# A change to a kernel

A Trainium2 kernel in raw Bass. Each change is traced through the code before it is run; then its result is given, and at the end why.

## The inputs

The reference program's inputs, by name, type and shape:

~~~text
x: float32 [8, 64, 256, 256]
L0_conv_gn_w: float32 [64]
L0_conv_gn_b: float32 [64]
L0_conv_gate_w: float32 [64, 64]
L0_conv_gate_b: float32 [64]
L0_conv_upd_w: float32 [64, 64]
L0_conv_upd_b: float32 [64]
L1_conv_norm1_w: float32 [64]
L1_conv_norm1_b: float32 [64]
L1_conv_fgn1_w: float32 [64, 2, 3, 3]
L1_conv_fgn1_b: float32 [64]
L1_conv_fgn2_w: float32 [1152, 64, 1, 1]
L1_conv_fgn2_b: float32 [1152]
L1_conv_norm2_w: float32 [64]
L1_conv_norm2_b: float32 [64]
L1_conv_ffn1_w: float32 [128, 64, 1, 1]
L1_conv_ffn1_b: float32 [128]
L1_conv_ffn2_w: float32 [64, 128, 1, 1]
L1_conv_ffn2_b: float32 [64]
~~~

## The kernel

This version passes the check below. Parts that the changes do not touch are left out, as marked.

~~~python
import numpy as np
import concourse.bass as bass
from concourse import mybir
from contextlib import ExitStack
FP32 = mybir.dt.float32
BF16 = mybir.dt.bfloat16
I32 = mybir.dt.int32
ALU = mybir.AluOpType
ACT = mybir.ActivationFunctionType
AX = mybir.AxisListType
C = 64
S = 256
HW = S * S
P = 128
KW = S // 2 + 1
GROUPS = 8
TAPS = 9
PW = KW + 2
TILE = 170
TILES = 10
CHUNK = TILE * TILES
CHUNKS = -(-S * PW // CHUNK)
# ... lines 23 to 26 left out
SPAN = ROWS * S
BLK = 512
BLKS = SPAN // BLK
NCH = S // ROWS
LNJ = SPAN // P
PACK = 2 * LNJ
PI = float(np.pi)
PI_BELOW = 3.1415925
class Memory:
    def __init__(self, nc, stack):
        self.nc, self.stack = nc, stack
    def sb(self, name, shape, dt=FP32):
        return self.stack.enter_context(self.nc.sbuf_tensor(name, shape, dt))
    def ps(self, name, shape):
        return self.stack.enter_context(self.nc.psum_tensor(name, shape, FP32))
    def sem(self, name):
        return self.stack.enter_context(self.nc.semaphore(name))
    def sems(self, name, n=2):
        return [self.sem(f"{name}_{i}") for i in range(n)]
def group_norm_statistics(nc, x_pairs, n_pairs, cst, d_scale, d_shift):
# ... lines 47 to 49 left out
    with ExitStack() as stack:
# ... lines 51 to 71 left out
        result_ready, stored = m.sem("st_result_ready"), m.sem("st_stored")
        view = x_pairs.rearrange("a p (n f) -> a n p f", f=span)
        with nc.Block() as block:
            @block.sync
            def _(sp):
                sp.dma_start(group_avg[:, :], cst["group_avg"]).then_inc(consts, 16)
                for half in range(2):
                    rows = slice(half * C, half * C + C)
                    sp.dma_start(wb[rows, 0:1], cst["gn_w"]).then_inc(consts, 16)
                    sp.dma_start(wb[rows, 1:2], cst["gn_b"]).then_inc(consts, 16)
# ... lines 82 to 87 left out
                sp.dma_start(d_scale, scale[:, :]).then_inc(stored, 16)
                sp.dma_start(d_shift, shift[:, :]).then_inc(stored, 16)
                sp.wait_ge(stored, 32)
            @block.vector
            def _(dve):
                n = [0]
                def link(ins):
                    n[0] += 1
                    ins.then_inc(step, 1)
# ... lines 97 to 100 left out
                with dve.Fori(0, chunks // 2) as i:
                    for s in range(2):
                        dve.wait_ge(loaded[s], i * 16 + 16)
                        for k in range(per):
                            ins = dve.bn_stats(stats[:, bass.ds(i * (2 * per) + (s * per + k), 1), :],
                                               x_in[s][:, k * BLK:(k + 1) * BLK])
                        ins.then_inc(counted[s], 1)
# ... lines 108 to 110 left out
                for a in range(n_pairs):
                    ins = dve.bn_aggr(mv[:, a, :], stats[:, a * each:(a + 1) * each, :])
                link(ins)
# ... lines 114 to 117 left out
                link(dve.tensor_tensor(std[:, :], mv[:, :, 0], mean_g[:, :], ALU.subtract))
                link(dve.tensor_tensor(std[:, :], std[:, :], std[:, :], ALU.mult))
                dve.tensor_tensor(var_c[:, :], std[:, :], mv[:, :, 1], ALU.add).then_inc(dev_ready, 1)
# ... lines 121 to 124 left out
                dve.tensor_scalar(shift[:, :], shift[:, :], -1.0, wb[:, 1:2], ALU.mult, ALU.add).then_inc(result_ready, 2)
# ... lines 126 to 137 left out
def load_layer_norm_constants(eng, cst, center, var_pack, spread, sem):
    eng.dma_start(center[:, :], cst["center"]).then_inc(sem, 16)
    eng.dma_start(var_pack[:, :, :], cst["var_pack"]).then_inc(sem, 16)
    for part in range(3):
        eng.dma_start(spread[part * PACK:part * PACK + PACK, :, :], cst["spread"]).then_inc(sem, 16)
def spreadable_reciprocals(dve, k, std, rstd, parts, middle, part_step, rstd_done):
# ... lines 144 to 147 left out
    dve.tensor_tensor(rstd[:, :], rstd[:, :], parts[0:PACK, :], ALU.subtract).then_inc(part_step, 1)
# ... lines 149 to 152 left out
    dve.tensor_tensor(parts[2 * PACK:3 * PACK, :], rstd[:, :], middle[:, :], ALU.subtract).then_inc(rstd_done, 1)
def gated_scan_layer(nc, x_pairs, n_pairs, cst, d_scale, d_shift, d_y, d_xn):
    with ExitStack() as stack:
        m = Memory(nc, stack)
        x_in = [m.sb(f"sc_x{s}", [P, SPAN]) for s in range(2)]
        gate = [m.sb(f"sc_gate{s}", [P, S, ROWS + 1]) for s in range(2)]
# ... lines 159 to 161 left out
        feed = m.sb("sc_feed", [P, S, ROWS + 1])
        down = [m.sb(f"sc_down{s}", [P, S, ROWS + 1]) for s in range(2)]
# ... lines 164 to 200 left out
        def schedule(eng, start_pair, front, middle, back, tail, lag=2):
            with eng.Fori(0, n_pairs) as a:
                def run(stage, i, position):
                    n = i * 2 + position
                    stage(a, n, position % 2, a * NCH + n, a * half + i + position // 2)
                def step(i, s, complete):
                    run(front, i, s)
                    run(middle, i, s - 1)
                    if complete:
                        run(back, i, s - lag)
                    run(tail, i, s - 1)
                start_pair(a)
                run(front, 0, 0)
                step(0, 1, False)
                for i in range(1, lag - 1):
                    for s in range(2):
                        step(i, s, i * 2 + s >= lag)
                with eng.Fori(lag - 1, half) as i:
                    for s in range(2):
                        step(i, s, True)
                run(middle, half, -1)
                run(back, half, -lag)
                run(tail, half, -1)
                for chunk in range(1 - lag, 0):
                    run(back, half, chunk)
        def nothing(*_):
            pass
        cols = lambda t, b: t[:, b * BLK:(b + 1) * BLK]
        row = lambda t, r: t[:, r * S:(r + 1) * S]
        by_row = lambda t: t[:, :, 1:].rearrange("p w r -> p r w")
        flat = lambda t: t[:, :, :].rearrange("p w r -> p (w r)")
        rows = lambda t: t.rearrange("p (r w) -> p r w", w=S)
        per_blk = BLK // S
# ... lines 234 to 237 left out
        with nc.Block() as block:
            @block.sync
            def _(sp):
# ... lines 241 to 244 left out
                for h in range(2):
                    r = slice(h * C, h * C + C)
# ... lines 247 to 254 left out
                schedule(sp, nothing, front, nothing, nothing, nothing)
# ... lines 256 to 259 left out
            def _(pe):
# ... lines 261 to 263 left out
                for signal in (var_mm, spread_mm, gate_mm, upd_mm):
                    pe.sem_inc(signal, 1)
                def start_pair(a):
                    pe.wait_ge(folded, a + 1)
                    pe.wait_ge(gates_done, a * (NCH * BLKS) + 2)
                    for j in range(2):
                        ins = pe.matmul(ps_gate[0][:, j:j + 1], w_raw[:, j, :], shift_a[:, :], start=True, stop=True)
                    ins.then_inc(bias_mm, 1)
# ... lines 272 to 288 left out
                def variance(a, n, s, k, ks):
                    pe.wait_ge(squared, k * BLKS + (BLKS + 2))
                    for j in range(LNJ):
                        ins = pe.matmul(ps_var[0:PACK, 0:P], var_pack[:, j, :], square[:, j * P:(j + 1) * P],
                                        start=(j == 0), stop=(j == LNJ - 1))
                    ins.then_inc(var_mm, 1)
                def back(a, n, s, k, ks):
                    pe.wait_ge(rstd_done, k + 2)
                    per = BLK // P
                    for b in range(BLKS):
                        pe.wait_ge(normed, k * BLKS + (b + 1))
                        for j in range(per):
                            ins = pe.matmul(ps_spread[b % 2][:, j * P:(j + 1) * P], spread[:, b * per + j, :], parts[:, :],
                                            start=True, stop=True)
                        ins.then_inc(spread_mm, 1)
                schedule(pe, start_pair, front, centre, back, variance)
            @block.scalar
            def _(act):
# ... lines 307 to 313 left out
                def front(a, n, s, k, ks):
                    act.wait_ge(down_done, k + 1)
                    act.wait_ge(fed, k + 1)
                    for b in range(BLKS):
                        act.wait_ge(gate_mm, k * BLKS + (b + 2))
                        act.activation(by_row(gate[s])[:, b * per_blk:(b + 1) * per_blk, :], rows(ps_gate[b % 2][:, :]),
# ... lines 320 to 342 left out
                schedule(act, start_pair, front, squares, back, deviation, lag=3)
            @block.gpsimd
            def _(pool):
# ... lines 346 to 349 left out
                def front(a, n, s, k, ks):
                    pool.wait_ge(scanned, k + 2)
                    pool.wait_ge(down_done, k + 2)
                    pool.tensor_tensor(by_row(feed), rows(keep[s][:, :]), rows(across[:, :]), ALU.mult).then_inc(fed, 1)
# ... lines 354 to 356 left out
                    pool.tensor_tensor(rows(y[s][:, :]), rows(x_in[s][:, :]), by_row(down[s]), ALU.add).then_inc(y_done, 1)
                schedule(pool, nothing, front, nothing, nothing, nothing)
            @block.vector
            def _(dve):
# ... lines 361 to 367 left out
                for signal in (rstd_done, scanned, fold_step):
                    dve.sem_inc(signal, 1)
# ... lines 370 to 373 left out
                def start_pair(a):
# ... lines 375 to 388 left out
                    dve.tensor_tensor(bias[:, :], b_raw[:, :], ps_gate[0][:, 0:2], ALU.add).then_inc(fold_step, 1)
                    dve.wait_ge(fold_step, a * 3 + 4)
                    dve.tensor_scalar(neg_bias[:, :], bias[:, 0:1], -1.0, None, ALU.mult).then_inc(bias_ready, 1)
                def front(a, n, s, k, ks):
                    for b in range(BLKS):
# ... lines 394 to 397 left out
                        dve.scalar_tensor_tensor(cols(drive, b), ps_upd[b % 2][:, :], bias[:, 1:2], cols(keep[s], b),
                                                 ALU.add, ALU.mult).then_inc(driven, 1)
                    dve.wait_ge(driven, k * BLKS + (BLKS + 2))
                    dve.wait_ge(fed, k + 2)
                    for r in range(ROWS):
                        ins = dve.tensor_tensor_scan(row(across, r), gate[s][:, :, r + 1], row(drive, r), 0.0,
                                                     ALU.mult, ALU.add)
                    ins.then_inc(scanned, 1)
                def height_scan(a, n, s, k, ks):
# ... lines 407 to 411 left out
                    dve.tensor_tensor_scan(flat(down[s]), flat(gate[s]), flat(feed), 0.0, ALU.mult,
                                           ALU.add).then_inc(down_done, 1)
# ... lines 414 to 439 left out
def constant_tables():
    n = np.arange(S)
    q = np.arange(P)
    ang = 2.0 * np.pi * np.outer(n, n[:KW]) / S
# ... lines 444 to 447 left out
    full = 2.0 * np.pi * np.outer(n, n) / S
    inverse_h = np.stack([np.cos(full), -np.sin(full), np.sin(full)], 1) / 16.0
    kw = np.arange(P)
    part = 2.0 * np.pi * np.outer(kw, n) / S
    twice = np.where(kw == 0, 1.0, 2.0)[:, None]
    from_re = twice * np.cos(part)
    from_im = -twice * np.sin(part)
# ... lines 455 to 464 left out
    tables = {
        "forward": tiles(forward), "inverse_h": tiles(inverse_h), "inverse_w": inverse_w,
# ... lines 467 to 470 left out
    return {k: np.ascontiguousarray(exact(v), dtype=np.float32) for k, v in tables.items()}
BATCH = 8
LOAD = 4
SIGN = -2 ** 31
def forward_spectrum(nc, d_xn, n_images, cst, d_mp):
    n_batches = n_images * C // BATCH
    with ExitStack() as stack:
        m = Memory(nc, stack)
        x_in = [m.sb(f"fs_x{s}", [P, 2, LOAD, S]) for s in range(2)]
        forward = m.sb("fs_forward", [P, 2, 3, 2 * KW])
        by_col = [m.sb(f"fs_by_col{s}", [P, 2, 2 * KW]) for s in range(2)]
        mirrored = [m.sb(f"fs_mirrored{s}", [P, 2, 2, P]) for s in range(2)]
        spec = [m.sb(f"fs_spec{s}", [P, BATCH, 2, 2 * KW]) for s in range(2)]
        work_a = m.sb("fs_work_a", [P, BATCH * 2, KW])
        work_b = m.sb("fs_work_b", [P, BATCH * 2, KW])
        work_c = m.sb("fs_work_c", [P, BATCH * 2, KW])
        mag = [m.sb(f"fs_mag{s}", [P, BATCH, 2, PW]) for s in range(2)]
        phase = [m.sb(f"fs_phase{s}", [P, BATCH, 2, PW]) for s in range(2)]
        tail = FLAT_IN - (S + 1) * PW
# ... lines 490 to 502 left out
        mag_done, stored = m.sem("fs_mag_done"), m.sems("fs_stored")
        x_v = d_xn.rearrange("(b g l) (t p) w -> b g t p l w", g=BATCH // LOAD, l=LOAD, p=P)
        rows_v = d_mp[:, :, PW:PW + S * PW].rearrange("g (n l) (t p w) -> g n t p l w", l=BATCH, p=P, w=PW)
        border_v = d_mp.rearrange("g (n q) f -> (g n) q f", q=C)
        n_border = 2 * n_images
        def re_im(s):
            flat = spec[s][:, :, :, :].rearrange("p c t f -> p (c t) f")
            return flat[:, :, 0:KW], flat[:, :, KW:2 * KW]
        def inner(tile_):
            return tile_[:, :, :, :].rearrange("p c t f -> p (c t) f")[:, :, 1:1 + KW]
        def schedule(eng, batch):
            batch(0, 0, None)
            with eng.Fori(0, n_batches // 2 - 1) as i:
                batch(i * 2 + 1, 1, (i * 2, 0, i))
                batch(i * 2 + 2, 0, (i * 2 + 1, 1, i))
            i = n_batches // 2 - 1
            batch(i * 2 + 1, 1, (i * 2, 0, i))
        last = (n_batches - 1, 1, n_batches // 2 - 1)
        with nc.Block() as block:
            @block.sync
            def _(sp):
                sp.dma_start(forward[:, :, :, :], cst["forward"]).then_inc(consts, 16)
                sp.wait_ge(zeroed, 1)
                with sp.Fori(0, n_border) as j:
                    sp.dma_start(border_v[j, :, 0:PW], zeros[0:C, 0:PW]).then_inc(border, 16)
                    sp.dma_start(border_v[j, :, (S + 1) * PW:FLAT_IN], zeros[0:C, :]).then_inc(border, 16)
                with sp.Fori(0, n_batches) as b:
                    for g in range(2):
                        sp.wait_ge(col_mm, b * BATCH + (g + 1) * LOAD)
# ... lines 532 to 535 left out
            def _(pe):
# ... lines 537 to 539 left out
                def along_height(b, c):
                    k = b * BATCH + c
                    if c % LOAD == 0:
                        pe.wait_ge(x_loaded[c // LOAD], b * 32 + 32)
                    pe.wait_ge(col_copied, k + 1)
                    pe.wait_ge(col_mirrored, k + 1)
                    for wt in range(2):
                        for t in range(2):
                            ins = pe.matmul(ps_col[c % 2][:, wt, 0:2 * KW],
                                            x_in[c // LOAD][:, t, c % LOAD, wt * P:wt * P + P],
                                            forward[:, t, 0, :], start=(t == 0), stop=(t == 1))
                    ins.then_inc(col_mm, 1)
                def along_width(k, c):
# ... lines 553 to 556 left out
                    for kt in range(2):
                        for wt in range(2):
                            for ri in range(2):
                                left = z[:, wt, ri * KW:ri * KW + P] if kt == 0 else mirrored[c % 2][:, wt, ri, :]
                                ins = pe.matmul(ps_spec[c % 2][:, kt, 0:2 * KW], left,
                                                forward[:, wt, 0 if ri == 0 else 1 + kt, :],
                                                start=(wt == 0 and ri == 0), stop=(wt == 1 and ri == 1))
                    ins.then_inc(spec_mm, 1)
# ... lines 565 to 569 left out
                schedule(pe, batch)
                along_width(n_batches * BATCH - 1, BATCH - 1)
            @block.scalar
            def _(act):
                act.sem_inc(col_copied, 2)
                act.sem_inc(spec_copied, 2)
                for s in range(2):
                    act.sem_inc(stored[s], 16)
                act.wait_ge(zeroed, 2)
                def copy_columns(k, c):
                    act.wait_ge(col_mm, k + (BATCH + 1))
                    act.wait_ge(spec_mm, k + 1)
                    act.activation(by_col[c % 2][:, :, :], ps_col[c % 2][:, :, 0:2 * KW], ACT.Copy).then_inc(col_copied, 1)
                def copy_spectrum(k, c, s, n):
# ... lines 584 to 586 left out
                    act.activation(spec[s][:, c, :, :], ps_spec[c % 2][:, :, 0:2 * KW], ACT.Identity,
                                   bias=tiny[:, 1:2]).then_inc(spec_copied, 1)
                def polar(step, n, s, ns):
                    re, im = re_im(s)
                    if step == 0:
                        act.wait_ge(spec_copied, n * BATCH + (BATCH + 2))
                        act.wait_ge(phase_done, n + 1)
                        act.activation(work_a[:, :, :], re, ACT.Square)
                        act.activation(work_b[:, :, :], im, ACT.Square).then_inc(squared, 1)
# ... lines 596 to 604 left out
                    elif step == 4:
                        act.wait_ge(rooted, n + 1)
                        act.wait_ge(stored[s], ns * 64 + 16)
# ... lines 608 to 612 left out
                    elif step == 7:
                        act.wait_ge(mag_done, n + 1)
                        act.wait_ge(phase_done, n + 2)
                        for g, plane in enumerate((mag[s], phase[s])):
                            for t in range(2):
                                act.dma_start(rows_v[g, n, t, :, :, :], plane[:, :, t, :]).then_inc(stored[s], 16)
# ... lines 619 to 625 left out
                schedule(act, batch)
# ... lines 627 to 629 left out
                for s in range(2):
                    act.wait_ge(stored[s], n_batches // 2 * 64 + 16)
            @block.gpsimd
            def _(pool):
# ... lines 634 to 639 left out
                def polar(n, s):
                    pool.wait_ge(squared, n + 1)
                    pool.tensor_tensor(work_a[:, :, :], work_a[:, :, :], work_b[:, :, :], ALU.add).then_inc(summed, 1)
# ... lines 643 to 648 left out
            def _(dve):
# ... lines 650 to 652 left out
                def mirror(k, c):
                    dve.wait_ge(col_copied, k + 3)
                    dve.wait_ge(spec_mm, k + 1)
                    for ri in range(2):
                        first = ri * KW
                        ins = dve.tensor_copy(mirrored[c % 2][:, :, ri, :],
                                              by_col[c % 2][:, :, first + 1:first + KW][:, :, ::-1])
                    ins.then_inc(col_mirrored, 1)
                def polar(step, n, s, ns):
                    re, im = re_im(s)
                    if step == 2:
                        dve.wait_ge(spec_copied, n * BATCH + (BATCH + 2))
                        dve.wait_ge(phase_done, n + 1)
                        dve.tensor_scalar(work_c[:, :, :].bitcast(I32), re.bitcast(I32), 2 ** 31 - 1, None,
# ... lines 667 to 669 left out
                        dve.scalar_tensor_tensor(work_a[:, :, :], work_c[:, :, :], 1e-18, work_b[:, :, :],
                                                 ALU.max, ALU.add).then_inc(divisor, 1)
                    elif step == 3:
                        dve.wait_ge(divisor, n + 1)
                        dve.tensor_scalar(work_c[:, :, :], re, 0.0, PI, ALU.is_lt, ALU.mult).then_inc(half_turn, 1)
                        dve.wait_ge(half_turn, n * 2 + 1)
                        c_int = work_c[:, :, :].bitcast(I32)
                        dve.scalar_tensor_tensor(c_int, im.bitcast(I32), SIGN, c_int,
                                                 ALU.bitwise_and, ALU.bitwise_or).then_inc(half_turn, 1)
                    elif step == 6:
                        dve.wait_ge(angle, n + 1)
                        b_int = work_b[:, :, :].bitcast(I32)
                        dve.scalar_tensor_tensor(b_int, re.bitcast(I32), SIGN, b_int,
# ... lines 683 to 685 left out
                        dve.wait_ge(stored[s], ns * 64 + 16)
                        dve.scalar_tensor_tensor(inner(phase[s]), work_b[:, :, :], 2.0, work_c[:, :, :],
                                                 ALU.mult, ALU.add).then_inc(phase_done, 1)
# ... lines 689 to 693 left out
                schedule(dve, batch)
                for c in range(BATCH):
                    polar(c, *last)
def dynamic_filter(nc, d_mp, n_images, cst, d_f):
# ... lines 698 to 703 left out
    with ExitStack() as stack:
# ... lines 705 to 730 left out
        trig_done, result_done, stored = m.sem("df_trig_done"), m.sem("df_result_done"), m.sem("df_stored")
        tile_of = lambda n, it, t: n * TILES + it * 2 + t
        at = lambda it, t: it * (2 * TILE) + t * TILE
        logits = lambda t: ps_logit[t][:, :, 0:T3]
        def schedule(eng, tile_step, between, after):
            def chunk(n, first=False, left=2):
                for it in range(STEPS):
                    steps_left = left * STEPS + STEPS - 1 - it
                    for t in range(2):
                        tile_step(n, it, t, steps_left)
                    after(n, it, left)
                    if not first:
                        between(n - 1, it)
            chunk(0, first=True)
            with eng.Fori(1, N - 2) as n:
                chunk(n)
            chunk(N - 2, left=1)
            chunk(N - 1, left=0)
            for it in range(STEPS):
                between(N - 1, it)
        def nothing(*_):
            pass
        with nc.Block() as block:
            @block.sync
            def _(sp):
# ... lines 756 to 762 left out
                sp.sem_inc(stored, 16)
# ... lines 764 to 769 left out
                def store(n):
                    sp.wait_ge(result_done, n + 2)
                    sp.wait_ge(stored, n * 32 + 16)
                    for g in range(2):
                        sp.dma_start(d_f[g, bass.ds(n // CHUNKS * C, C), bass.ds(n % CHUNKS * CHUNK, CHUNK)],
                                     turned[g * C:g * C + C, :]).then_inc(stored, 16)
# ... lines 776 to 779 left out
                with sp.Fori(1, N - 3) as n:
                    sp.wait_ge(window_used, n * TILES + (TILES + 2))
                    load(n + 3)
                    store(n - 1)
                with sp.Fori(N - 3, N + 1) as n:
                    store(n - 1)
                sp.wait_ge(stored, N * 32 + 16)
            @block.tensor
            def _(pe):
# ... lines 789 to 791 left out
                def convolve(n, it, t):
# ... lines 793 to 795 left out
                    for shift in range(t * 6, t * 6 + 6):
                        window = n % 3 * WIN + at(it, 0) + (shift // 4 * PW + shift % 4)
                        ins = pe.matmul(ps_conv[:, 0:TILE], conv_w[:, shift // 4, shift % 4, :, :],
                                        plane[:, bass.ds(window, TILE, 2)], start=(shift == 0), stop=(shift == 11))
                    if t == 1:
                        ins.then_inc(conv_mm, 1)
                def tile_step(n, it, t, steps_left):
# ... lines 803 to 805 left out
                    for tap in range(TAPS):
                        ins = pe.matmul(ps_logit[t][:, tap // 3, tap % 3 * TILE:tap % 3 * TILE + TILE],
                                        filter_w[:, tap, :], hidden[:, bass.ds(n % 2 * CHUNK + at(it, t), TILE)],
                                        start=(tap % 3 == 0), stop=False, skip_group_check=True)
                    ins.then_inc(logit_mm, 1)
# ... lines 811 to 813 left out
                    for b in range(3):
                        ins = pe.matmul(ps_logit[t][:, b, 0:T3], neg_identity[:, :],
                                        largest[t][:, :].unsqueeze(1).to_broadcast([P, 3, TILE]),
                                        start=False, stop=True, skip_group_check=True)
                    ins.then_inc(shifted, 1)
# ... lines 819 to 821 left out
                schedule(pe, tile_step, nothing, nothing)
            @block.scalar
            def _(act):
# ... lines 825 to 828 left out
                def copy_conv(n, it):
                    act.wait_ge(conv_mm, n * STEPS + (it + 1))
                    for odd in range(2):
                        act.activation(hidden[0:C, bass.ds(n % 2 * CHUNK + (it * (2 * TILE) + odd), TILE, 2)],
                                       ps_conv[odd * C:odd * C + C, 0:TILE],
                                       ACT.Identity, bias=conv_b[odd * C:odd * C + C, 0:1]).then_inc(conv_copied, 1)
# ... lines 835 to 845 left out
                def between(n, it):
# ... lines 847 to 854 left out
                    elif it == 2:
                        act.wait_ge(filtered, n + 1)
                        act.activation(turned[0:C, :], turned[C:P, :], ACT.Abs).then_inc(quarter_step, 1)
                        act.activation(sums[C:P, 1, bass.ds(base, CHUNK)], sums[0:C, 1, bass.ds(base, CHUNK)],
                                       ACT.Copy).then_inc(trig_done, 1)
# ... lines 860 to 876 left out
                act.preload_act_table_set("natural_log_exp_and_others")
                schedule(act, tile_step, between, after)
            @block.gpsimd
            def _(pool):
                pool.memset(hidden[C:C + 1, :], 1.0).then_inc(ones_set, 1)
                pool.sem_inc(sum_done, 2)
                def tile_step(n, it, t, steps_left):
                    T = tile_of(n, it, t)
                    w, acc = terms[t], partial[t]
                    pool.wait_ge(exped, T + 3)
                    pool.wait_ge(sum_done, T + 1)
                    pool.tensor_tensor(acc[:, 0, :, :], w[:, 0, 0:4, :], w[:, 0, 4:8, :], ALU.add).then_inc(sum_step, 1)
                    pool.wait_ge(sum_step, T * 3 + 1)
                    pool.wait_ge(halved, T + 1)
                    pool.tensor_tensor(acc[:, :, 0:2, :], acc[:, :, 0:2, :], acc[:, :, 2:4, :], ALU.add).then_inc(sum_step, 1)
                    pool.wait_ge(sum_step, T * 3 + 2)
                    pool.tensor_tensor(acc[:, :, 0, :], acc[:, :, 0, :], acc[:, :, 1, :], ALU.add).then_inc(sum_step, 1)
                    pool.wait_ge(result_done, n)
                    pool.wait_ge(sum_step, T * 3 + 3)
                    pool.tensor_tensor(sums[:, :, bass.ds(n % 2 * CHUNK + at(it, t), TILE)], acc[:, :, 0, :],
                                       w[:, :, 8, :], ALU.add).then_inc(sum_done, 1)
                schedule(pool, tile_step, nothing, nothing)
            @block.vector
            def _(dve):
                dve.sem_inc(window_used, 2)
                dve.sem_inc(divided, 1)
                dve.sem_inc(result_done, 1)
                dve.memset(quarter[0:C, 0:1], PI / 2)
                dve.memset(quarter[0:C, 1:2], -1.0)
                dve.memset(quarter[C:P, 0:1], 0.0)
                dve.memset(quarter[C:P, 1:2], 1.0).then_inc(prepared, 1)
                dve.wait_ge(consts, 7 * 16)
                dve.tensor_copy(neg_identity[:, :], neg_identity32[:, :])
                for row in range(3):
                    dve.memset(conv_w[:, row, 3, 0, :], 0.0)
                    dve.memset(conv_w[:, row, 0, 1, :], 0.0)
                    for tap in range(3):
                        for odd in range(2):
                            ins = dve.tensor_scalar(conv_w[:, row, tap + odd, odd, :], group_of[:, :],
                                                    conv_taps[:, row * 3 + tap:row * 3 + tap + 1], None, ALU.mult)
                ins.then_inc(prepared, 1)
                def find_max(T, t):
                    dve.wait_ge(logit_mm, T + 1)
                    dve.tensor_reduce(largest[t][:, :], logits(t).rearrange("p b (c q) -> p q b c", q=TILE),
                                      AX.XY, ALU.max).then_inc(max_done, 1)
                def tile_step(n, it, t, steps_left):
                    T = tile_of(n, it, t)
                    if steps_left or not t:
                        find_max(T + 1, 1 - t)
                    first = plane[:, bass.ds(n % 3 * WIN + at(it, t), TILE)]
                    window = bass.AP(tensor=first.tensor, offset=first.offset,
                                     ap=[list(first.ap[0]), [PW, 3], [1, 3], [1, TILE]])
                    w = terms[t]
                    dve.wait_ge(sum_done, T + 1)
                    dve.wait_ge(exped, T + 3)
                    dve.tensor_tensor(w[:, 1, :, :].rearrange("p (a b) q -> p a b q", a=3),
                                      w[:, 0, :, :].rearrange("p (a b) q -> p a b q", a=3), window,
                                      ALU.mult).then_inc(window_used, 1)
                    dve.wait_ge(window_used, T + 3)
                    dve.tensor_tensor(partial[t][:, 1, :, :], w[:, 1, 0:4, :], w[:, 1, 4:8, :], ALU.add).then_inc(halved, 1)
                def between(n, it):
                    base = n % 2 * CHUNK
                    whole = sums[:, 1, bass.ds(base, CHUNK)]
                    if it == 1:
                        dve.wait_ge(inverted, n + 1)
                        dve.tensor_tensor(whole, whole, sums[:, 0, bass.ds(base, CHUNK)], ALU.mult).then_inc(divided, 1)
                        dve.wait_ge(stored, n * 32 + 16)
                        dve.wait_ge(divided, n + 2)
                        dve.tensor_scalar(turned[C:P, :], sums[C:P, 1, bass.ds(base, CHUNK)], PI_BELOW, -PI_BELOW,
                                          ALU.min, ALU.max).then_inc(filtered, 1)
                    elif it == STEPS - 1:
                        dve.wait_ge(trig_done, n * 2 + 2)
                        dve.tensor_tensor(turned[:, :], turned[:, :], whole, ALU.mult).then_inc(result_done, 1)
                find_max(0, 0)
                schedule(dve, tile_step, between, nothing)
def inverse_spectrum(nc, d_f, n_images, cst, d_x):
    n_batches = n_images * C // LOAD
    with ExitStack() as stack:
        m = Memory(nc, stack)
        f_re = [m.sb(f"is_f_re{s}", [P, 2, LOAD, KW]) for s in range(2)]
# ... lines 957 to 962 stand in the diff
        ps_re = m.ps("is_ps_re", [P, LOAD, S])
        ps_im = m.ps("is_ps_im", [P, LOAD, S])
# ... lines 965 to 970 stand in the diff
        def schedule(eng, real, imaginary, image_of):
            real(0, 0, 0)
            with eng.Fori(0, n_batches // 2 - 1) as i:
                for s in range(2):
                    imaginary(i * 2 + s, s, i)
                    real(i * 2 + (s + 1), 1 - s, i + s)
                    image_of(i * 2 + s, s, i)
            i = n_batches // 2 - 1
            imaginary(i * 2, 0, i)
            real(i * 2 + 1, 1, i)
            image_of(i * 2, 0, i)
            imaginary(i * 2 + 1, 1, i)
            image_of(i * 2 + 1, 1, i)
        def nothing(*_):
            pass
        with nc.Block() as block:
            @block.sync
            def _(sp):
                sp.dma_start(inverse_h[:, :, :, :], cst["inverse_h"]).then_inc(consts, 16)
                sp.dma_start(inverse_w[:, :, :], cst["inverse_w"]).then_inc(consts, 16)
                for s in range(2):
                    sp.sem_inc(loaded[s], 16)
                def load(n, s, ns):
                    sp.wait_ge(im_mm, n * 2 + 2)
                    sp.wait_ge(loaded[s], ns * 64 + 16)
                    for g, part in enumerate((f_re, f_im)):
                        for t in range(2):
                            sp.dma_start(part[s][:, t, :, :], f_v[g, n, t, :, :, 0:KW]).then_inc(loaded[s], 16)
                schedule(sp, load, nothing, nothing)
            @block.tensor
            def _(pe):
                pe.sem_inc(im_mm, 4)
                pe.wait_ge(consts, 32)
                def along_height(n, s, out, tables, copied, signal):
# ... lines 1005 to 1014 stand in the diff
                    pe.wait_ge(loaded[s], ns * 64 + 80)
                    along_height(n, s, ps_re, (0, 1), re_copied, re_mm)
                def imaginary_part(n, s, ns):
                    pe.wait_ge(fixed, n + 1)
                    along_height(n, s, ps_im, (2, 0), im_copied, im_mm)
                def along_width(n, s, ns):
                    for c in range(LOAD):
                        pe.wait_ge(re_copied, n * 2 + (c // 2 + 3))
                        pe.wait_ge(im_copied, n * 2 + (c // 2 + 3))
                        pe.wait_ge(x_copied, n * LOAD + (c + 1))
                        for t in range(2):
                            for ri, part in enumerate((col_re, col_im)):
                                ins = pe.matmul(ps_x[:, c, t, :], part[s][:, c, t * P:t * P + P], inverse_w[:, ri, :],
                                                start=(ri == 0), stop=(ri == 1))
                        ins.then_inc(x_mm, 1)
# ... lines 1030 to 1069 stand in the diff
        m = Memory(nc, stack)
        y = [m.sb(f"ff_y{s}", [P, SPAN]) for s in range(2)]
        x = [m.sb(f"ff_x{s}", [P, SPAN]) for s in range(2)]
        x1 = [m.sb(f"ff_x1{s}", [P, SPAN]) for s in range(2)]
        result = [m.sb(f"ff_result{s}", [P, SPAN]) for s in range(2)]
        square = m.sb("ff_square", [P, SPAN])
        centered = [m.sb(f"ff_centered{s}", [P, SPAN]) for s in range(2)]
        normed = [m.sb(f"ff_normed{i}", [P, BLK]) for i in range(2)]
        hidden = [m.sb(f"ff_hidden{i}", [P, 2, BLK]) for i in range(2)]
        std, rstd = m.sb("ff_std", [PACK, P]), m.sb("ff_rstd", [PACK, P])
        center = m.sb("ff_center", [P, P])
        var_pack = m.sb("ff_var_pack", [P, LNJ, PACK])
        spread32 = m.sb("ff_spread32", [3 * PACK, LNJ, P])
        spread = m.sb("ff_spread", [3 * PACK, LNJ, P], BF16)
        parts = m.sb("ff_parts", [3 * PACK, P], BF16)
        middle_part = m.sb("ff_middle_part", [PACK, P], BF16)
        w1_raw, w1 = m.sb("ff_w1_raw", [P, 2 * C]), m.sb("ff_w1", [P, 2 * C])
        w2 = m.sb("ff_w2", [2 * C, C])
        b1_raw, b1, b2 = m.sb("ff_b1_raw", [2 * C, 1]), m.sb("ff_b1", [2 * C, 1]), m.sb("ff_b2", [P, 1])
        ln_wb = m.sb("ff_ln_wb", [P, 2])
        eps = m.sb("ff_eps", [P, 1])
        ps_center = [m.ps(f"ff_ps_center{i}", [P, BLK]) for i in range(2)]
        ps_var = ps_center[1]
        ps_spread = [m.ps(f"ff_ps_spread{i}", [P, BLK]) for i in range(2)]
        ps_hidden = [m.ps(f"ff_ps_hidden{i}", [P, BLK]) for i in range(2)]
        ps_out = [m.ps(f"ff_ps_out{i}", [P, BLK]) for i in range(2)]
        consts, prepared, bias_mm = m.sem("ff_consts"), m.sem("ff_prepared"), m.sem("ff_bias_mm")
        loaded, stored = m.sems("ff_loaded"), m.sems("ff_stored")
        added, center_mm, squared = m.sem("ff_added"), m.sem("ff_center_mm"), m.sem("ff_squared")
        var_mm, std_done, rstd_done = m.sem("ff_var_mm"), m.sem("ff_std_done"), m.sem("ff_rstd_done")
        part_step = m.sem("ff_part_step")
        spread_mm, norm_done = m.sem("ff_spread_mm"), m.sem("ff_norm_done")
        first_mm, gelu_done, second_mm, out_done = (m.sem("ff_first_mm"), m.sem("ff_gelu_done"),
                                                    m.sem("ff_second_mm"), m.sem("ff_out_done"))
        cols = lambda t, b: t[:, b * BLK:(b + 1) * BLK]
        y_v = d_y.rearrange("a p (n f) -> a n p f", f=SPAN)
        x_v = d_x.rearrange("(a p) h w -> a p (h w)", p=P).rearrange("a p (n f) -> a n p f", f=SPAN)
        out_v = out_pairs.rearrange("a p (n f) -> a n p f", f=SPAN)
        n_consts = 5 * 16 + 9 * 16
        def schedule(eng, opening, back, closing, first_closing=None):
            opening(0, 0, 0)
            (first_closing or closing)(0, 0, 0)
            with eng.Fori(0, N // 2 - 1) as i:
                for s in (1, 0):
                    k = i * 2 + (2 - s)
                    ks = i + (1 - s)
                    opening(k, s, ks)
                    back(i * 2 + (1 - s), 1 - s, i)
                    closing(k, s, ks)
            opening(N - 1, 1, N // 2 - 1)
            back(N - 2, 0, N // 2 - 1)
            closing(N - 1, 1, N // 2 - 1)
            back(N - 1, 1, N // 2 - 1)
        def nothing(*_):
            pass
        with nc.Block() as block:
            @block.sync
            def _(sp):
                load_layer_norm_constants(sp, cst, center, var_pack, spread32, consts)
                sp.dma_start(w2[:, :], cst["ffn2_wT"]).then_inc(consts, 16)
                sp.dma_start(b1_raw[:, :], cst["ffn1_b"]).then_inc(consts, 16)
                for h in range(2):
                    r = slice(h * C, h * C + C)
                    sp.dma_start(w1_raw[r, :], cst["ffn1_wT"]).then_inc(consts, 16)
                    sp.dma_start(b2[r, :], cst["ffn2_b"]).then_inc(consts, 16)
                    sp.dma_start(ln_wb[r, 0:1], cst["norm2_w"]).then_inc(consts, 16)
                sp.dma_start(ln_wb[0:C, 1:2], cst["norm2_b"]).then_inc(consts, 16)
                def load(k, s, ks):
                    sp.wait_ge(added, k * BLKS + BLKS)
                    sp.dma_start(y[s][:, :], y_v[k // NCH, k % NCH, :, :]).then_inc(loaded[s], 16)
                    sp.dma_start(x[s][:, :], x_v[k // NCH, k % NCH, :, :]).then_inc(loaded[s], 16)
                schedule(sp, load, nothing, nothing)
                for s in range(2):
                    sp.wait_ge(stored[s], N // 2 * 16 + 16)
            @block.gpsimd
            def _(pool):
                pool.sem_inc(added, 2 * BLKS)
                def add(k, s, ks):
                    pool.wait_ge(loaded[s], ks * 32 + 32)
                    for b in range(BLKS):
                        pool.wait_ge(out_done, k * BLKS + (b + 1))
                        pool.tensor_tensor(cols(x1[s], b), cols(y[s], b), cols(x[s], b), ALU.add).then_inc(added, 1)
                schedule(pool, add, nothing, nothing)
            @block.tensor
            def _(pe):
# ... lines 1155 to 1167 left out
                def variance(k, s, ks):
                    pe.wait_ge(squared, k * BLKS + (BLKS + 2))
                    for j in range(LNJ):
                        ins = pe.matmul(ps_var[0:PACK, 0:P], var_pack[:, j, :], square[:, j * P:(j + 1) * P],
                                        start=(j == 0), stop=(j == LNJ - 1))
                    ins.then_inc(var_mm, 1)
                def network(k, s, ks):
                    per = BLK // P
                    pe.wait_ge(rstd_done, k + 1)
                    for step in range(BLKS + 2):
                        b = step
                        if b < BLKS:
                            pe.wait_ge(norm_done, k * BLKS + (b + 1))
                            for j in range(per):
                                ins = pe.matmul(ps_spread[b % 2][:, j * P:(j + 1) * P], spread[:, b * per + j, :], parts[:, :],
                                                start=True, stop=True)
                            ins.then_inc(spread_mm, 1)
                        b = step - 1
                        if 0 <= b < BLKS:
                            pe.wait_ge(norm_done, k * BLKS + (b + 3))
                            for i in range(2):
                                r = slice(i * C, i * C + C)
# ... lines 1190 to 1193 left out
                        if b >= 0:
                            pe.wait_ge(out_done, k * BLKS + (BLKS + b + 3))
                            for i in range(2):
                                r = slice(i * C, i * C + C)
# ... lines 1198 to 1200 left out
                schedule(pe, centre, network, variance)
            @block.scalar
            def _(act):
# ... lines 1204 to 1206 left out
                def squares(k, s, ks):
                    for b in range(BLKS):
# ... lines 1209 to 1212 left out
                        act.activation(cols(centered[s], b), ps_center[b % 2][:, :], ACT.Copy).then_inc(squared, 1)
# ... lines 1214 to 1226 left out
                def store(k, s):
                    act.wait_ge(out_done, k * BLKS + 3 * BLKS)
                    act.dma_start(out_v[k // NCH, k % NCH, :, :], result[s][:, :]).then_inc(stored[s], 16)
                def deviation_and_store(k, s, ks):
                    deviation(k, s, ks)
                    store(k - 1, 1 - s)
                schedule(act, squares, gelus, deviation_and_store, deviation)
                store(N - 1, 1)
            @block.vector
            def _(dve):
                dve.sem_inc(norm_done, 2)
                dve.sem_inc(out_done, 2 * BLKS)
                for s in range(2):
                    dve.sem_inc(stored[s], 16)
# ... lines 1241 to 1245 left out
                dve.tensor_tensor(b1[:, :], ps_var[:, 0:1], b1_raw[:, :], ALU.add).then_inc(prepared, 1)
# ... lines 1247 to 1250 left out
                def norms(k, s, ks):
                    dve.wait_ge(stored[s], ks * 16 + 16)
                    for step in range(BLKS + 2):
# ... lines 1254 to 1260 left out
                        if b >= 0:
                            dve.wait_ge(second_mm, k * (2 * BLKS) + (2 * b + 6))
                            dve.scalar_tensor_tensor(cols(result[s], b), ps_out[b % 2][:, :], b2[:, 0:1],
                                                     cols(x1[s], b), ALU.add, ALU.add).then_inc(out_done, 1)
                schedule(dve, nothing, norms, reciprocals)
def build_program(nc, args, out):
# ... lines 1267 to 1272 left out
    d_xn = nc.dram_tensor("xn_scratch", (n_pairs * P, S, S), FP32).ap()
    d_mp = nc.dram_tensor("polar_scratch", (2, n_images * C, FLAT_IN), FP32).ap()
    d_f = nc.dram_tensor("filtered_scratch", (2, n_images * C, FLAT_OUT), FP32).ap()
    d_x = nc.dram_tensor("image_scratch", (n_images * C, S, S), FP32).ap()
# ... lines 1277 to 1312 left out
~~~

## The check

Each version is built for the chip and then run in the instruction-level simulator with its race detector on. The run must end, and the outputs must be finite and agree with the reference within bounds. A version can fail by a data race, a semaphore race, a deadlock, NaN or inf, wrong values, a read of memory that it has not written, or a refusal by the build. The simulator fills memory that was never written with NaN and refuses most reads of bytes that still belong to an earlier tile.

## Change 1, to the kernel above

~~~diff
--- before.py
+++ after.py
@@ -957,6 +957,7 @@
         f_im = [m.sb(f"is_f_im{s}", [P, 2, LOAD, KW]) for s in range(2)]
         col_re = [m.sb(f"is_col_re{s}", [P, LOAD, S]) for s in range(2)]
         col_im = [m.sb(f"is_col_im{s}", [P, LOAD, S]) for s in range(2)]
+        cos_re, cos_im = (m.sb(f"is_cos_{part}", [P, LOAD, KW]) for part in ("re", "im"))
         image = [m.sb(f"is_image{s}", [P, LOAD, 2, S]) for s in range(2)]
         inverse_h = m.sb("is_inverse_h", [P, 2, 3, S])
         inverse_w = m.sb("is_inverse_w", [P, 2, S])
@@ -965,6 +966,7 @@
         ps_x = m.ps("is_ps_x", [P, LOAD, 2, S])
         consts, loaded, stored = m.sem("is_consts"), m.sems("is_loaded"), m.sems("is_stored")
         re_mm, re_copied, fixed_step, fixed = m.sem("is_re_mm"), m.sem("is_re_copied"), m.sem("is_fixed_step"), m.sem("is_fixed")
+        cos_re_copied, cos_im_copied = m.sem("is_cos_re_copied"), m.sem("is_cos_im_copied")
         im_mm, im_copied, x_mm, x_copied = m.sem("is_im_mm"), m.sem("is_im_copied"), m.sem("is_x_mm"), m.sem("is_x_copied")
         f_v = d_f[:, :, 0:S * PW].rearrange("g (n l) (t p w) -> g n t p l w", l=LOAD, p=P, w=PW)
         x_v = d_x.rearrange("(n l) (t p) w -> n t p l w", l=LOAD, p=P)
@@ -1005,10 +1007,11 @@
                     for c in range(LOAD):
                         if c % 2 == 0:
                             pe.wait_ge(copied, n * 2 + (c // 2 + 1))
-                        for t in range(2):
-                            for ri, part in enumerate((f_re, f_im)):
-                                ins = pe.matmul(out[:, c, :], part[s][:, t, c, 0:P], inverse_h[:, t, tables[ri], :],
-                                                start=(t == 0 and ri == 0), stop=(t == 1 and ri == 1))
+                        for table, part in zip(tables, (f_re, f_im)):
+                            place, rows = (slice(0, KW), slice(0, KW)) if table == 0 else (slice(KW, S), slice(1, KW - 1))
+                            for t in range(2):
+                                ins = pe.matmul(out[:, c, place], part[s][:, t, c, 0:P], inverse_h[:, t, table, rows],
+                                                start=(t == 0), stop=(t == 1))
                         if c % 2:
                             ins.then_inc(signal, 1)
                 def real_part(n, s, ns):
@@ -1030,40 +1033,52 @@
                 schedule(pe, real_part, imaginary_part, along_width)
             @block.scalar
             def _(act):
-                act.sem_inc(re_copied, 2)
-                act.sem_inc(im_copied, 2)
-                def copy(n, s, out, source, ready, signal, credits):
+                act.sem_inc(x_copied, LOAD)
+                for s in range(2):
+                    act.sem_inc(stored[s], 16)
+                def copy_cosines(n, out, source, ready, signal, credits):
                     for b in range(2):
+                        chans = slice(2 * b, 2 * b + 2)
                         act.wait_ge(ready, n * 2 + (b + 1 + credits))
-                        act.activation(out[s][:, 2 * b:2 * b + 2, :], source[:, 2 * b:2 * b + 2, :],
-                                       ACT.Copy).then_inc(signal, 1)
-                def copy_re(n, s, ns):
-                    act.wait_ge(x_copied, n * LOAD)
-                    copy(n, s, col_re, ps_re, re_mm, re_copied, 0)
-                def copy_im(n, s, ns):
-                    copy(n, s, col_im, ps_im, im_mm, im_copied, 4)
+                        act.activation(out[:, chans, :], source[:, chans, 0:KW], ACT.Copy).then_inc(signal, 1)
+                def real_cosines(n, s, ns):
+                    copy_cosines(n, cos_re, ps_re, re_mm, cos_re_copied, 0)
+                def imaginary_cosines(n, s, ns):
+                    copy_cosines(n, cos_im, ps_im, im_mm, cos_im_copied, 4)
+                def copy_x(n, s, ns):
+                    act.wait_ge(stored[s], ns * 32 + 16)
+                    for c in range(LOAD):
+                        act.wait_ge(x_mm, n * LOAD + (c + 1))
+                        act.activation(image[s][:, c, :, :], ps_x[:, c, :, :], ACT.Copy).then_inc(x_copied, 1)
                 def store(n, s, ns):
+                    copy_x(n, s, ns)
                     act.wait_ge(x_copied, n * LOAD + 2 * LOAD)
                     for t in range(2):
                         act.dma_start(x_v[n, t, :, :, :], image[s][:, :, t, :]).then_inc(stored[s], 16)
-                schedule(act, copy_re, copy_im, store)
+                schedule(act, real_cosines, imaginary_cosines, store)
                 for s in range(2):
                     act.wait_ge(stored[s], n_batches // 2 * 32 + 16)
             @block.vector
             def _(dve):
-                dve.sem_inc(x_copied, LOAD)
-                for s in range(2):
-                    dve.sem_inc(stored[s], 16)
-                def fix(n, s, ns):
+                dve.sem_inc(re_copied, 2)
+                dve.sem_inc(im_copied, 2)
+                def rows(n, s, out, cosines, source, ready, signal):
+                    for b in range(2):
+                        chans = slice(2 * b, 2 * b + 2)
+                        even, odd = cosines[:, chans, 1:KW - 1], source[:, chans, KW:S]
+                        dve.wait_ge(ready, n * 2 + (b + 1))
+                        dve.tensor_copy(out[s][:, chans, 0:KW:KW - 1], cosines[:, chans, 0:KW:KW - 1])
+                        dve.tensor_tensor(out[s][:, chans, 1:KW - 1], even, odd, ALU.add)
+                        dve.tensor_tensor(out[s][:, chans, KW:S][:, :, ::-1], even, odd, ALU.subtract).then_inc(signal, 1)
+                def imaginary_rows(n, s, ns):
+                    rows(n, s, col_im, cos_im, ps_im, cos_im_copied, im_copied)
+                def real_rows(n, s, ns):
+                    dve.wait_ge(x_copied, n * LOAD)
+                    rows(n, s, col_re, cos_re, ps_re, cos_re_copied, re_copied)
                     dve.wait_ge(re_mm, n * 2 + 2)
                     dve.tensor_copy(f_im[s][:, :, :, 0], f_re[s][:, :, :, KW - 1])
                     dve.tensor_scalar(f_re[s][:, :, :, 0], f_im[s][:, :, :, KW - 1], -1.0, None, ALU.mult).then_inc(fixed, 1)
-                def copy_x(n, s, ns):
-                    dve.wait_ge(stored[s], ns * 32 + 16)
-                    for c in range(LOAD):
-                        dve.wait_ge(x_mm, n * LOAD + (c + 1))
-                        dve.tensor_copy(image[s][:, c, :, :], ps_x[:, c, :, :]).then_inc(x_copied, 1)
-                schedule(dve, fix, nothing, copy_x)
+                schedule(dve, real_rows, imaginary_rows, nothing)
 def feed_forward(nc, d_y, d_x, n_pairs, cst, out_pairs):
     N = n_pairs * NCH
     with ExitStack() as stack:
~~~

### Trace

1. The hunks in order:
 - New SBUF `cos_re`, `cos_im`, each [P, 4, 129] fp32, single buffers.
 - New semaphores `cos_re_copied`, `cos_im_copied`, starting at 0.
 - PE `along_height`: one group per table, cosine columns 0:129 and sine columns 129:256 of `ps_re`/`ps_im`.
 - ACT: copies the cosine halves to `cos_*`, takes over `copy_x`, and seeds `x_copied` with 4 and `stored[s]` with 16.
 - DVE: seeds `re_copied` and `im_copied` with 2, combines halves into `col_*`, and runs the fix at the end of `real_rows`.

2. Arithmetic. `inverse_h` is [cos, -sin, sin]. `real_part` passes tables (0, 1): f_re with cos goes to 0:129, and f_im with -sin to 129:256 using rows 1:128. That is 127 columns on both sides. `imaginary_part` passes (2, 0): f_re with sin goes to 129:256, f_im with cos to 0:129. Cosine is even under h to 256-h and sine is odd, so out[h] = C + D and out[256-h] = C - D. At h = 0 and 128 the sine vanishes. The old sum over both parts and both `t` is reproduced.

3. Do the DVE indices agree? `even` is cosine h = 1..127 and `odd` is sine element j for h = j+1. The add writes columns 1..127. The subtract writes `KW:S` reversed, so j lands at 255-j = 256-(j+1), as required. `0:KW:KW-1` is 0:129:128, two elements, 0 and 128. The three writes cover 2+127+127 = 256 columns exactly, so no byte of `col_*` stays unwritten.

4. PSUM accumulation. A channel is 1 KiB, so channels 0,1 share bank 0 and 2,3 share bank 1. Each bank takes four groups in turn, each with `start=(t == 0), stop=(t == 1)`. Does the second group's start harm the first? By the Trainium skill's PSUM page, the first flag clears written-bits over the bank but not data. The earlier group has already received its t=1 matmul, and its columns are disjoint. No group is open when another starts.

5. Legality. Matmul outputs are 129 or 127 fp32 columns and stay within one bank; the largest column end is channel 1 at 512. Each DVE add or subtract has one SBUF input and one PSUM input, so the limit of one PSUM tensor input is met. Output is fp32 in SBUF at 4-byte starts, with all operands starting at partition 0. The reversed output is a free-dimension step of -1; the Trainium skill's DVE page names step ±1 for 2x_1P, and `mirror` already uses -1 on an input. ACT copies PSUM to SBUF, which is allowed. The added space is 2 * 2064 bytes per partition, in a scope of about 60 KiB.

6. Batch 0, real half. PE waits `re_copied` >= 1 and 2; the DVE seed is 2. Channels 0,1 bring `re_mm` to 1, and ACT waits for 0+0+1+0 = 1, copies bank 0 cosines, `cos_re_copied` = 1. DVE waits for 1, then reads `cos_re` and bank 0 sines. The same path serves bank 1 at 2. ACT and DVE thus read a bank one after the other, so no collision arises. `re_copied` ends at 4.

7. Is single-buffered `cos_re` overwritten early? ACT writes its first half for n=1 after `re_mm` >= 3. PE reaches 3 only after `re_copied` >= 3, which DVE's subtract raises for batch 0, half 0. The copy and add stand before that subtract on the same strict-FIFO queue. For a middle n=10: `re_mm` >= 21 follows `re_copied` >= 21 = 2 + 18 + 1, half 0 of batch 9. The chain holds for the last batch too. The `re_copied` wait also protects the cosine columns in PSUM, because DVE had waited for ACT's copy of them.

8. Imaginary half. PE seeds `im_mm` with 4; ACT waits n*2+b+5, so 5 and 6 at n=0, matching the first increments. PE's wait for n=1 is `im_copied` >= 3, after half 0 of `imaginary_rows(0)`. `cos_im` has the same closed chain.

9. Reuse of `col_re[s]` and `col_im[s]`. `real_rows(n)` waits `x_copied` >= 4n. With the seed of 4, this means batches through n-2 have been copied out, after their width matmuls. At n=2 the value is 8, reached by `copy_x(0)`. `imaginary_rows(n)` has no such wait, but DVE's order is R0, I0, R1, I1, so R(n) with its wait always precedes it. PE's width waits at n=0, `re_copied` and `im_copied` >= 3 then 4, count both DVE halves.

10. The fix. DVE waits `re_mm` >= 2n+2, so PE has finished reading the real inputs. It writes `f_im[...,0]` from `f_re[...,128]` and `f_re[...,0]` from `f_im[...,128]`; neither reads the other's output. PE's imaginary part waits `fixed` >= n+1. The next load in that slot waits `im_mm` >= 2n+2; n=2 requires 6 = 4+2, after I0. Closed.

11. Moved image copy. ACT waits `stored[s]` >= 32ns+16, with 16 seeded on ACT, then `x_mm` >= 4n+c+1, and writes `image[s]`. Before its DMAs it waits `x_copied` >= 4n+8, the seed plus all copies through n. That is needed because queue issue is not completion, and the line is kept. PE reuses bank c of `ps_x` only after `x_copied` >= 4n+c+1, which at n=1 is 5, the copy of batch 0, channel 0.

12. Could the moved work form a cycle? PE: R0 I0 R1 X0 I1 R2 X1. ACT: RC0 IC0 RC1 CX0 IC1 RC2 CX1. DVE: RR0 IR0 RR1 IR1 RR2. RR0 raises `fixed` for I0. R1 needs RR0. RR1 needs `x_copied` 4, the seed. X0 needs RR0 and IR0. I1 needs RR1, which needs only RC1. R2 needs RR1. RR2 needs CX0, ahead of RC2 on ACT. At the tail, I(N-2), R(N-1), X(N-2), I(N-1), X(N-1) run in the same relation. No cycle appears.

13. Semaphore producers. The new pair and `x_copied` belong to ACT; `re_copied` and `im_copied` to DVE; `stored[s]` has ACT's seed and ACT-issued DMAs. Each `stored` wait asks for the full total of that slot's previous DMAs, so partial increments cannot meet it. The final wait, n_batches//2*32+16, equals that total.

14. Weighing: no fault was found. The riskiest access is ACT's overwrite of single-buffered `cos_re`/`cos_im`, closed by PE's `pe.wait_ge(copied, n * 2 + (c // 2 + 1))` on DVE's count. What remains is builder treatment of the reversed output and the strided two-element slice. The forecast is a pass.

Verdict before the run: it passes the check (chance of passing: 88 in 100).

### Result

The version passed the check.

## Why change 1 passed

A near version was refused by the build:

~~~text
AssertionError: tensor_tensor: in0 and in1 cannot both be in PSUM; an instruction reads at most one non-scalar input from PSUM (copy one to SBUF first)
  line 1070, in _: schedule(dve, real_rows, imaginary_rows, nothing)
  line 972, in schedule: real(0, 0, 0)
  line 1066, in real_rows: rows(n, s, col_re, ps_re, re_mm, re_copied, 0)
  line 1060, in rows: dve.tensor_tensor(out[s][:, chans, 1:KW - 1], even, odd, ALU.add)
~~~

From that version to this one:

~~~diff
--- before.py
+++ after.py
@@ -958,4 +958,5 @@
         col_re = [m.sb(f"is_col_re{s}", [P, LOAD, S]) for s in range(2)]
         col_im = [m.sb(f"is_col_im{s}", [P, LOAD, S]) for s in range(2)]
+        cos_re, cos_im = (m.sb(f"is_cos_{part}", [P, LOAD, KW]) for part in ("re", "im"))
         image = [m.sb(f"is_image{s}", [P, LOAD, 2, S]) for s in range(2)]
         inverse_h = m.sb("is_inverse_h", [P, 2, 3, S])
@@ -966,4 +967,5 @@
         consts, loaded, stored = m.sem("is_consts"), m.sems("is_loaded"), m.sems("is_stored")
         re_mm, re_copied, fixed_step, fixed = m.sem("is_re_mm"), m.sem("is_re_copied"), m.sem("is_fixed_step"), m.sem("is_fixed")
+        cos_re_copied, cos_im_copied = m.sem("is_cos_re_copied"), m.sem("is_cos_im_copied")
         im_mm, im_copied, x_mm, x_copied = m.sem("is_im_mm"), m.sem("is_im_copied"), m.sem("is_x_mm"), m.sem("is_x_copied")
         f_v = d_f[:, :, 0:S * PW].rearrange("g (n l) (t p w) -> g n t p l w", l=LOAD, p=P, w=PW)
@@ -1035,4 +1037,13 @@
                 for s in range(2):
                     act.sem_inc(stored[s], 16)
+                def copy_cosines(n, out, source, ready, signal, credits):
+                    for b in range(2):
+                        chans = slice(2 * b, 2 * b + 2)
+                        act.wait_ge(ready, n * 2 + (b + 1 + credits))
+                        act.activation(out[:, chans, :], source[:, chans, 0:KW], ACT.Copy).then_inc(signal, 1)
+                def real_cosines(n, s, ns):
+                    copy_cosines(n, cos_re, ps_re, re_mm, cos_re_copied, 0)
+                def imaginary_cosines(n, s, ns):
+                    copy_cosines(n, cos_im, ps_im, im_mm, cos_im_copied, 4)
                 def copy_x(n, s, ns):
                     act.wait_ge(stored[s], ns * 32 + 16)
@@ -1045,5 +1056,5 @@
                     for t in range(2):
                         act.dma_start(x_v[n, t, :, :, :], image[s][:, :, t, :]).then_inc(stored[s], 16)
-                schedule(act, nothing, nothing, store)
+                schedule(act, real_cosines, imaginary_cosines, store)
                 for s in range(2):
                     act.wait_ge(stored[s], n_batches // 2 * 32 + 16)
@@ -1052,17 +1063,17 @@
                 dve.sem_inc(re_copied, 2)
                 dve.sem_inc(im_copied, 2)
-                def rows(n, s, out, source, ready, signal, credits):
+                def rows(n, s, out, cosines, source, ready, signal):
                     for b in range(2):
                         chans = slice(2 * b, 2 * b + 2)
-                        even, odd = source[:, chans, 1:KW - 1], source[:, chans, KW:S]
-                        dve.wait_ge(ready, n * 2 + (b + 1 + credits))
-                        dve.tensor_copy(out[s][:, chans, 0:KW:KW - 1], source[:, chans, 0:KW:KW - 1])
+                        even, odd = cosines[:, chans, 1:KW - 1], source[:, chans, KW:S]
+                        dve.wait_ge(ready, n * 2 + (b + 1))
+                        dve.tensor_copy(out[s][:, chans, 0:KW:KW - 1], cosines[:, chans, 0:KW:KW - 1])
                         dve.tensor_tensor(out[s][:, chans, 1:KW - 1], even, odd, ALU.add)
                         dve.tensor_tensor(out[s][:, chans, KW:S][:, :, ::-1], even, odd, ALU.subtract).then_inc(signal, 1)
                 def imaginary_rows(n, s, ns):
-                    rows(n, s, col_im, ps_im, im_mm, im_copied, 4)
+                    rows(n, s, col_im, cos_im, ps_im, cos_im_copied, im_copied)
                 def real_rows(n, s, ns):
                     dve.wait_ge(x_copied, n * LOAD)
-                    rows(n, s, col_re, ps_re, re_mm, re_copied, 0)
+                    rows(n, s, col_re, cos_re, ps_re, cos_re_copied, re_copied)
                     dve.wait_ge(re_mm, n * 2 + 2)
                     dve.tensor_copy(f_im[s][:, :, :, 0], f_re[s][:, :, :, KW - 1])
~~~

The likeliest break was the operand placement of the DVE add and subtract. The cosine and sine halves both come out of matmuls, so both start in PSUM.

The near version took `even, odd = source[:, chans, 1:KW - 1], source[:, chans, KW:S]`, with `source` being `ps_re`. The build stopped at the first such add: "in0 and in1 cannot both be in PSUM".

This version takes `even` from `cosines`, the SBUF buffer that ACT fills with `act.activation(out[:, chans, :], source[:, chans, 0:KW], ACT.Copy)`. Only `odd` stays in PSUM. The rule is in the message and in the Trainium skill's PSUM page. That page adds that a chip given two PSUM inputs reads the second as zeros and reports no error.

The copy brings a new order to keep, and it is kept. DVE waits on `cos_re_copied` or `cos_im_copied` before it reads. PE waits on `re_copied` or `im_copied`, raised by the subtract, before it refills the bank. ACT's next overwrite of the single `cos_re` or `cos_im` waits for that refill through `re_mm` or `im_mm`. At n=1, half 0, `re_mm` >= 3 requires `re_copied` >= 3, the seed of 2 plus batch 0's first subtract.

The trace in hindsight. The forecast was right. Step 5 decided it, with one SBUF and one PSUM input for each add and subtract; step 7 closed the order that the copy adds.
Step 12 is false in "which needs only RC1": `real_rows(1)` also waits for `x_copied` >= 4 and stands behind `imaginary_rows(0)` on the DVE queue, which needs IC0 and so I0. Each of these is seeded or waits only for PE work ahead of I1, so no cycle follows.
Recounted and right: 2 * 2064 bytes added; 61,600 bytes in the printed scope; `re_copied` 21 = 2 + 18 + 1; `im_mm` 6 = 4 + 2; `x_copied` 8 for `real_rows(2)`.
The build and pass settle step 14's doubts about the reversed output and the two-element slice for the checker; a chip was not run.

To carry over. When a change combines two matmul results in one VectorE instruction, check that at most one tensor input is in PSUM. If a single SBUF buffer holds the copied half, follow the semaphore chain from its last read to its next overwrite.
